# A change to a kernel

A Trainium2 kernel in raw Bass. Each change is traced through the code before it is run; then its result is given, and at the end why.

## The inputs

The reference program's inputs, by name, type and shape:

~~~text
x: float32 [6250, 256]
src: int32 [100000]
dst: int32 [100000]
L0_gnn_W: float32 [256, 256]
L0_gnn_a_l: float32 [1, 4, 64]
L0_gnn_a_r: float32 [1, 4, 64]
L0_ffn_W_gat: float32 [256, 16]
L0_ffn_att_src: float32 [4, 4]
L0_ffn_att_dst: float32 [4, 4]
L0_ffn_b_gat: float32 [16]
L0_ffn_ln_gamma: float32 [16]
L0_ffn_ln_beta: float32 [16]
L0_ffn_W1: float32 [4, 256, 512]
L0_ffn_b1: float32 [4, 512]
L0_ffn_W2: float32 [4, 512, 256]
L0_ffn_b2: float32 [4, 256]
L0_ffn_edge_index: int32 [2, 131072]
~~~

## The kernel

This version passes the check below. Parts that the changes do not touch are left out, as marked.

~~~python
import numpy as np
from contextlib import ExitStack
import concourse.bass as bass
from concourse import mybir
from concourse.alu_op_type import AluOpType as ALU
F32 = mybir.dt.float32
F16 = mybir.dt.float16
BF16 = mybir.dt.bfloat16
I32 = mybir.dt.int32
F32R = mybir.dt.float32r
ACT = mybir.ActivationFunctionType
AX_X = mybir.AxisListType.X
P = 128
LANE_BITS = 7
# ... lines 15 to 36 left out
    def wait(self, value=None):
        self.eng.wait_ge(self.sem, self.base + self.n if value is None else value)
    def enter(self, r, per_round):
        self.before, self.per_round = self.base + self.n, per_round
# ... lines 41 to 54 left out
SLOT_BITS = 17
SLOTS = 1 << (SLOT_BITS - LANE_BITS)
# ... lines 57 to 65 left out
def runs_of(bits, *layouts):
    out = []
    for b in sorted(bits, key=layouts[0].get, reverse=True):
        steps = [lay[b] for lay in layouts]
# ... lines 70 to 74 left out
def pairs(buf, offset, dims):
# ... lines 76 to 94 left out
class Sort:
    def __init__(self, nc, sems, q, ctx, tag, edges, key_dram, val_dram, n_nodes, c, psum):
        def sb(name, s, dt=F32):
            return ctx.enter_context(nc.sbuf_tensor(f"{tag}_{name}", s, dt))
        def sem(name):
            return sems.new(f"{tag}_{name}")
        self.rows = max(p for p in range(1, P + 1) if edges % p == 0 and edges // p <= SLOTS)
# ... lines 102 to 105 left out
        self.buf = [sb("code", [P, SLOTS]), sb("spare", [P, SLOTS])]
# ... lines 107 to 109 left out
        self.s_over, self.s_back, self.s_turned, self.s_half = sem("over"), sem("back"), sem("turned"), sem("half")
# ... lines 111 to 114 left out
    def codes(self, v):
# ... lines 116 to 132 left out
    def short_levels(self, v, levels, after=None):
# ... lines 134 to 147 left out
    def high_stages(self, v, k):
        n = k - SHORT - 1
        d, cur = k if k < SLOT_BITS else None, None
        for a in range(k - 1, LANE_BITS - 1, -1):
            to = (a + LANE_BITS + 1) % 2
            dst = topped(TURNED, k) if a > LANE_BITS else layout(*cut_bits(k), *kept_bits(k))
            if cur is None:
# ... lines 155 to 157 left out
                v.wait_ge(self.s_turned, 4 * n + 2)
# ... lines 159 to 166 left out
    def low_stages(self, v, k):
        n = k - SHORT - 1
        d, lay, top = k if k < SLOT_BITS else None, layout(*range(LANE_BITS), *cut_bits(k)), cut_bits(k)[-1]
        for value in range(2):
            one, _, low, high = exchange_views(self.psum, lay, self.buf[0], lay, LANE_BITS - 1, d, (top, value))
            v.wait_ge(self.s_turned, 4 * n + 3 + value)
# ... lines 173 to 179 left out
    def copy_over(self, a, n):
        a.wait_ge(self.s_turned, n * 4 + 1)
        a.activation(self.half[:, :], self.psum[:, SLOTS // 2:SLOTS], ACT.Copy).then_inc(self.s_half, 1)
    def copy_back(self, a, n):
        for value in range(2):
            a.wait_ge(self.s_turned, n * 4 + (3 + value))
            bank = self.psum[:, value * SLOTS // 2:(value + 1) * SLOTS // 2].rearrange("p (c b i) -> p c b i", b=2, i=P // 2)
            a.activation(self.half[:, value * SLOTS // 4:(value + 1) * SLOTS // 4].rearrange("p (c i) -> p c i", i=P // 2),
                         bank[:, :, 1, :], ACT.Copy).then_inc(self.s_half, 1)
    def turn_over(self, pe, n):
        pe.wait_ge(self.s_over, n + 1)
        for at in range(8):
            e = (at + 4) % 8
            last = pe.transpose(self.psum[:, e * P:(e + 1) * P], self.buf[0][:, e * P:(e + 1) * P], self.c["ident"][:, :])
            if at % 4 == 3:
                last.then_inc(self.s_turned, 1)
    def turn_back(self, pe, n):
        pe.wait_ge(self.s_back, n + 1)
        for e in range(8):
            last = pe.transpose(self.psum[:, e * P:(e + 1) * P], pairs(self.buf[1], e, [(8, P)]), self.c["ident"][:, :])
            if e % 4 == 3:
                last.then_inc(self.s_turned, 1)
# ... lines 202 to 205 left out
    def tensor(self, pe, first):
        with pe.Fori(first, LONG) as n:
            self.turn_over(pe, n)
            self.turn_back(pe, n)
class RunIndex:
    def __init__(self, nc, ctx, tag, J, n_tiles):
        def sb(name, s, dt=F32):
            return ctx.enter_context(nc.sbuf_tensor(f"{tag}_{name}", s, dt))
        T = n_tiles
        self.J, self.T = J, T
        self.col, self.newrun = sb("col", [P, J], I32), sb("newrun", [P, J], BF16)
# ... lines 217 to 220 left out
class RankTiles:
    def __init__(self, nc, ctx, n_tiles, psum):
        def sb(name, s, dt=F32):
            return ctx.enter_context(nc.sbuf_tensor(f"rank_{name}", s, dt))
# ... lines 225 to 230 left out
        self.n, self.many = sb("n", [P, T, 2]), sb("many", [P, T])
        self.first, self.last = sb("first", [P, T + 1]), sb("last", [P, T])
# ... lines 233 to 341 left out
class Runs:
    def __init__(self, sems, q, tag, index, order, tiles, c, iota):
        assert index.J == SLOTS and order.rows == P and order.cols == SLOTS
        self.index, self.J, self.q, self.c, self.code = index, index.J, q, c, order.out
# ... lines 346 to 352 left out
    def load_prior(self, a):
        a.wait_ge(self.s_sorted, self.sorted)
        for lo, hi in EVENLY:
            a.dma_start(self.prior[lo + 1:hi + 1, :].bitcast(F32), self.code[lo:hi, :]).then_inc(self.s_prior, 16)
        a.wait_ge(self.s_blank_next, 1)
        a.dma_start(self.next[0:P - 1, :], self.code[1:P, 0:1]).then_inc(self.s_prior, 16)
    def read(self, v):
        J, c, x = self.J, self.c, self.index
        code = self.code[:, :].bitcast(I32)
# ... lines 362 to 412 left out
class Spread:
    def __init__(self, nc, sems, q, ctx, tag, runs, own, own_table, width):
        def sb(name, s, dt=F32):
            return ctx.enter_context(nc.sbuf_tensor(f"{tag}_{name}", s, dt))
        def sem(name):
            return sems.new(f"{tag}_{name}")
        J = runs.J
# ... lines 420 to 459 left out
class Attend:
    RING = 3
    def __init__(self, nc, top, q, ctx, tag, runs, own_edge, carry, table, D, unit, picked):
        def sb(name, s, dt=F32):
            return ctx.enter_context(nc.sbuf_tensor(f"{tag}_{name}", s, dt))
        def sem(name):
            return top.new(f"{tag}_{name}")
        J, U, W = runs.J, unit, D + 2 * HEADS
        assert J % U == 0
        self.runs, self.own_edge, self.table, self.D, self.U, self.W, self.J = runs, own_edge, table, D, U, W, J
        self.units, self.F, self.picked = J // U, D // HEADS, picked
        self.sums = nc.dram_tensor(f"{tag}_sums", [P * J + 1, W], F32, kind="Internal").ap()
        self.nothing, self.s_nothing, self.s_blank = sb("nothing", [1, W]), sem("nothing"), sem("nothing_made")
# ... lines 473 to 480 left out
    def gpsimd(self, g):
        U, TW = self.U, self.D + HEADS
# ... lines 483 to 490 left out
    def sync(self, sp):
        U, rows = self.U, P * self.J
# ... lines 493 to 495 left out
        for u in range(self.units):
            z = u % self.RING
            sp.wait_ge(self.s_scanned, u + 1)
            sp.dma_start(sums[:, u * U:(u + 1) * U, :], self.ring[z][:, :, :]).then_inc(self.s_stored[z], 16)
        for z in range(self.RING):
            sp.wait_ge(self.s_stored[z], 16 * len(range(z, self.units, self.RING)))
        sp.wait_ge(self.s_nothing, 16)
    def begin_vector(self, v):
        U, q = self.U, self.q
# ... lines 505 to 510 left out
    def scores(self, v, u):
        U, D, F, W, runs, q = self.U, self.D, self.F, self.W, self.runs, self.q
        rows, z = self.ring[u % self.RING], u % self.RING
        high, prior = self.high[u % 2], self.high[1 - u % 2]
        new = runs.newrun[:, u * U:(u + 1) * U]
        v.wait_ge(self.s_rows[z], 16 * sum(U - self.picked[i] for i in range(z, u + 1, self.RING)))
# ... lines 517 to 523 left out
        for h in range(HEADS):
            q.step(v.tensor_tensor_scan(high[:, h, 1:U + 1], new, self.score[:, h, :], prior[:, h, U:U + 1],
                                        ALU.add, ALU.max))
        q.wait()
        q.step(v.tensor_tensor(self.drop[:, 1, :, :], high[:, :, 0:U],
                               new.unsqueeze(1).to_broadcast([P, HEADS, U]), ALU.add))
        q.step(v.tensor_tensor(self.drop[:, 0, :, :], self.score[:, :, :], high[:, :, 1:U + 1], ALU.subtract))
        q.wait()
        q.step(v.tensor_tensor(self.drop[:, 1, :, :], self.drop[:, 1, :, :], high[:, :, 1:U + 1], ALU.subtract))
        q.wait()
        v.sem_inc(self.s_drop, 1)
        q.step(v.tensor_copy(rows[:, :, D + HEADS:W], high[:, :, 1:U + 1].rearrange("p h u -> p u h")))
# ... lines 536 to 538 left out
    def weigh_first(self, v, u):
        U, D, F, q = self.U, self.D, self.F, self.q
        rows = self.ring[u % self.RING]
# ... lines 542 to 545 left out
        for a in range(0, U, step):
            b = min(a + step, U)
# ... lines 548 to 557 left out
        rows, decay = self.ring[u % self.RING], self.factor[:, 1, :, :]
# ... lines 559 to 561 left out
    def weigh_second(self, v, u):
        q, rows = self.q, self.ring[u % self.RING]
        q.eng = v
        self.scan(v, u, self.D // 4, self.D)
        q.wait()
        v.tensor_copy(self.carry[:, :], rows[:, self.U - 1, :]).then_inc(self.s_scanned, 1)
        v.wait_ge(self.s_scanned, u + 1)
    def exponents(self, a, u):
        a.wait_ge(self.s_drop, u + 1)
        a.activation(self.factor[:, :, :, :], self.drop[:, :, :, :], ACT.Exp).then_inc(self.s_exp, 1)
# ... lines 572 to 578 stand in the diff
        def sem(name):
            return ctx.enter_context(nc.semaphore(f"pick_{name}"))
# ... lines 581 to 590 stand in the diff
        self.ps_rows = [ctx.enter_context(nc.psum_tensor(f"pick_rows{i}", [P, 512], F32)) for i in range(self.BANKS)]
        self.s_att, self.s_code, self.s_turned, self.s_codes = sem("att"), sem("code"), sem("turned"), sem("codes")
        self.s_node, self.s_hot = sem("node"), sem("hot")
        self.s_kept, self.s_done = sem("kept"), sem("done")
    def place(self, nc, ctx, temps):
        def sb(name, s, dt=F32):
            return ctx.enter_context(nc.sbuf_tensor(f"pick_{name}", s, dt))
        n, S, D = self.n, self.SPAN, self.D
        self.table = sb("table", [P, 2, self.G, S * D], F32R)
        self.hot = [sb(f"hot{z}", [P, self.G, self.COLS * P], F32R) for z in range(2)]
        self.prod, self.tile = sb("prod", [P, 2, D, S]), sb("tile", [P, n])
        self.code, self.whole, self.node, self.group = [temps[:, i * n:(i + 1) * n] for i in range(4)]
    def load(self, sp):
        sp.dma_start(self.att[:, :], self.att_dram.partition_broadcast(P)).then_inc(self.s_att, 16)
    def codes_vector(self, v):
        q, n, U, D, S, G = self.q, self.n, self.U, self.D, self.SPAN, self.G
        q.eng = v
        def do(ins):
            q.step(ins)
            q.wait()
        col = self.runs.col[:, :].rearrange("p (u k) -> p u k", k=U)
        whole, node = self.whole.bitcast(I32), self.node.bitcast(I32)
# ... lines 613 to 622 stand in the diff
        q.step(v.tensor_copy(self.code, node))
        q.wait()
        do(v.tensor_scalar(self.group, self.tile[:, :], float(S), None, ALU.is_ge))
        for g in range(2, G):
            do(v.scalar_tensor_tensor(out=self.group, in0=self.tile[:, :], scalar=float(g * S), in1=self.group,
# ... lines 628 to 630 left out
        q.step(v.scalar_tensor_tensor(out=self.code, in0=self.group, scalar=float(P), in1=self.code,
                                      op0=ALU.mult, op1=ALU.add))
        q.step(v.memset(self.codes, 0.0))
        q.step(v.tensor_copy(self.first[:, :], self.c["ident"][:, 0:self.ROUND]))
# ... lines 635 to 638 left out
    def table_vector(self, v, spare):
        q, T, D, S, G = self.q, self.T, self.D, self.SPAN, self.G
# ... lines 641 to 645 left out
        rest = spare[:, 0:size].rearrange("p (g d s) -> p g d s", g=G, s=S)
        whole, high = spare[:, 0:size], spare[:, size:2 * size]
        q.step(v.memset(rest[:, G - 1, :, :], 0.0))
        q.wait()
        for g in range(G):
            lo, hi = g * S, min((g + 1) * S, T)
            q.step(v.tensor_copy(rest[:, g, :, 0:hi - lo], self.rows[:, lo:hi, 0:D].rearrange("p t d -> p d t")))
# ... lines 653 to 655 left out
        q.step(v.tensor_tensor(self.table[:, 1, :, :].rearrange("p g n -> p (g n)"), whole, high, ALU.subtract))
        q.wait()
        v.sem_inc(self.s_kept, self.BANKS)
        v.wait_ge(self.s_att, 16)
        v.wait_ge(self.s_node, 1)
# ... lines 661 to 681 stand in the diff
            last = pe.matmul(self.ps_node[:, k * P:(k + 1) * P], self.first[:, row:row + 1].to_broadcast([P, P]),
                             self.codes[:, bass.ds(at, P)], start=True, stop=True)
        return last
    def tensor(self, pe, r, slot):
        G, per = self.G, self.ROUND // self.COLS
        i, half = divmod(slot, 2)
        if half == 0:
            pe.wait_ge(self.s_hot, r * (per * G) + (i + 1) * G)
            self.nodes(pe, r * P + (i + 1) // per * P, (i + 1) % per)
        for k in range(2):
            pe.wait_ge(self.s_kept, r * self.ROUND + (slot * 2 + k + 1))
            last = self.column(pe, self.ps_rows[k], i % 2, half * 2 + k)
        return last
    def column(self, pe, bank, z, k):
        S, G, D = self.SPAN, self.G, self.D
# ... lines 697 to 705 left out
    def slots(self, s):
        first = s + s // 4
        return range(first, first + 1 + (s % 4 == 3))
    def take(self, v, slot):
        S, D = self.SPAN, self.D
        tiles = self.c["iota16"][:, 0:S].unsqueeze(1).to_broadcast([P, D, S])
        for k in range(2):
            n = slot * 2 + k
            v.scalar_tensor_tensor(out=self.prod[:, k, :, :], in0=tiles, scalar=self.tile[:, n:n + 1],
                                   in1=self.ps_rows[k][:, 0:S * D].rearrange("p (d s) -> p d s", d=D),
                                   op0=ALU.is_equal, op1=ALU.mult).then_inc(self.s_kept, 1)
    def put(self, v, att, slot):
        q, D = self.q, self.D
        q.eng = v
        chunk, half = divmod(slot, 2)
        u, first, many, i = self.chunk[chunk]
        rows = att.ring[u % att.RING]
        if half == 0 and chunk + 1 < self.chunks:
            self.hots(v, chunk + 1)
        at = first + i * self.COLS + 2 * half
        if i == 0 and half == 0 and u >= att.RING:
            v.wait_ge(att.s_stored[u % att.RING], 16 * (u // att.RING))
        v.wait_ge(self.s_kept, self.BANKS + slot * 2 + 2)
        q.step(v.tensor_reduce(rows[:, at:at + 2, 0:D], self.prod[:, :, :, :], AX_X, ALU.add))
        q.wait()
        if half and (i + 1) * self.COLS == many:
            space = self.prod[:, :, :, :].rearrange("p k d s -> p (k d s)")[:, 0:many * D]
            q.step(v.tensor_tensor(space.rearrange("p (n d) -> p n d", d=D), rows[:, first:first + many, 0:D],
                                   self.att[:, :].unsqueeze(1).to_broadcast([P, many, D]), ALU.mult))
            q.wait()
            q.step(v.tensor_reduce(rows[:, first:first + many, D:D + HEADS],
                                   space.rearrange("p (n h f) -> p n h f", n=many, h=HEADS), AX_X, ALU.add))
            q.wait()
    def end_vector(self, v):
        v.sem_inc(self.s_done, 1)
class Collect:
    SPACE = (3 + 4 * HEADS) * P
    def __init__(self, nc, top, q, ctx, tag, runs, att, acc, c, space, psum=None, stored=(), patches=None, mended=None):
        def sb(name, s, dt=F32):
            return ctx.enter_context(nc.sbuf_tensor(f"{tag}_{name}", s, dt))
        def sem(name):
            return top.new(f"{tag}_{name}")
        def ps(name):
            return ctx.enter_context(nc.psum_tensor(f"{tag}_{name}", [P, 512], F32))
        self.runs, self.att, self.acc, self.c, self.stored = runs, att, acc, c, stored
        self.patches, self.mended = patches, mended
        W = att.W
# ... lines 753 to 762 left out
        self.s_share, self.s_linked, self.s_turn, self.s_turned = sem("share"), sem("linked"), sem("turn"), sem("turned")
        self.s_sum, self.s_tail, self.s_two, self.s_scale = sem("sum"), sem("tail"), sem("two"), sem("scale")
        self.s_fixed, self.s_put, self.s_blank = sem("fixed"), sem("put"), sem("blank")
# ... lines 766 to 768 left out
        runs, att = self.runs, self.att
# ... lines 770 to 792 left out
        att, runs, c, D, q = self.att, self.runs, self.c, self.att.D, self.q
# ... lines 794 to 805 left out
        att, runs, c, D, F, W = self.att, self.runs, self.c, self.att.D, self.att.F, self.att.W
# ... lines 807 to 853 left out
    def scalar(self, a):
# ... lines 855 to 857 left out
        a.activation(self.shareT[:, :, :], self.ps_turn[:, 0:HEADS * P].rearrange("p (h q) -> p h q", h=HEADS), ACT.Copy)\
            .then_inc(self.s_turned, 1)
        a.wait_ge(self.s_two, 1)
        a.activation(self.scale[:, :, :], self.two[:, :, :], ACT.Exp).then_inc(self.s_scale, 1)
    def tensor(self, pe):
        att, c, D, F = self.att, self.c, self.att.D, self.att.F
        pe.wait_ge(self.s_spread, 1)
        for h in range(HEADS):
            pe.matmul(self.ps_high[:, h * P:(h + 1) * P], c["ones"][:, :], self.spread[:, h, :], start=True, stop=True)
        pe.matmul(self.ps_row[:, 0:P], c["ones"][:, :], self.spread[:, HEADS, :], start=True, stop=True)\
            .then_inc(self.s_seen, 1)
        pe.wait_ge(self.s_linked, 1)
        for h in range(HEADS):
            last = pe.transpose(self.ps_turn[:, h * P:(h + 1) * P], self.share[:, h, :], c["ident"][:, :])
        last.then_inc(self.s_turn, 1)
        pe.wait_ge(self.s_turned, 1)
        for h in range(HEADS):
            pe.matmul(self.ps_sum[:, h * F:(h + 1) * F], self.shareT[:, h, :], att.carry[:, h * F:(h + 1) * F],
                      start=True, stop=True)
            last = pe.matmul(self.ps_sum[:, D + h:D + h + 1], self.shareT[:, h, :], att.carry[:, D + h:D + h + 1],
                             start=True, stop=True)
        last.then_inc(self.s_sum, 1)
class Join(Collect):
    def __init__(self, nc, top, q, ctx, tag, runs, att, acc, c, space, hot):
        super().__init__(nc, top, q, ctx, tag, runs, att, acc, c, space)
        T, D = runs.T, att.D
        def sb(name, s):
            return ctx.enter_context(nc.sbuf_tensor(f"{tag}_{name}", s, F32))
# ... lines 886 to 889 left out
        self.pairs = [(i, min(i + 2, BATCH)) for i in range(0, BATCH, 2)]
# ... lines 891 to 910 left out
    def divided(self, v):
        D, F = self.att.D, self.att.F
# ... lines 913 to 922 left out
        (lo, hi), D = self.pairs[b], self.att.D
# ... lines 924 to 926 left out
        (lo, hi), D = self.pairs[b], self.att.D
# ... lines 928 to 931 left out
class Normalise:
    def tiles(self, nc, ctx, sems, tag, q, c, x_dram, w_dram, own_dram, far_dram, n_tiles):
        def sb(name, s, dt=F32):
            return ctx.enter_context(nc.sbuf_tensor(f"{tag}_{name}", s, dt))
        def sem(name):
            return sems.new(f"{tag}_{name}")
        T, D, DIM = n_tiles, w_dram.shape[1], x_dram.shape[1]
        K = DIM // P
# ... lines 940 to 1025 left out
class First(Normalise):
    AFTER_STAGE = {6: 0, 17: 1, 27: 2, 38: 3}
    AHEAD, BESIDE = 28, ((1, 4), (2, 4), (3, 4), (3, 2))
    def __init__(self, nc, sems, q, ctx, c, x_dram, w_dram, own_dram, far_dram, own, table, own_table):
        sb, sem = self.tiles(nc, ctx, sems, "np1", q, c, x_dram, w_dram, own_dram, far_dram, own.shape[1])
        def ps(name):
            return ctx.enter_context(nc.psum_tensor(f"np1_{name}", [P, 512], F32))
        self.own, self.table, self.own_table = own, table, own_table
        self.xnT, self.rows = sb("xnT", [P, 2, self.K, P]), sb("rows", [P, 2, BATCH, self.D + 2 * HEADS])
# ... lines 1035 to 1067 left out
    def figures(self, a, g, i):
# ... lines 1069 to 1071 left out
        for n in (2 * i, 2 * i + 1):
            t, done = g * BATCH + n % BATCH, g * 2 * BATCH + n
            if n == BATCH:
                a.wait_ge(self.s_sum, done)
                a.activation(self.negative[:, at], self.total[:, at], ACT.Copy, scale=-1.0 / self.DIM).then_inc(self.s_negative, 1)
# ... lines 1077 to 1094 left out
    def step_scalar(self, a, t):
# ... lines 1096 to 1100 left out
        if 1 <= t <= self.T:
# ... lines 1102 to 1104 left out
            a.activation(self.xnT[:, (t - 1) % 2, :, :],
                         self.psT[(t - 1) % 2][:, 0:K * P].rearrange("p (k n) -> p k n", k=K), ACT.Copy).then_inc(self.s_xnT, 1)
# ... lines 1107 to 1125 left out
    def project_tensor(self, pe, t):
        W = self.D + 2 * HEADS
# ... lines 1128 to 1134 left out
    def steps(self, level):
# ... lines 1136 to 1138 left out
class Middle(Normalise):
    EARLY = 4
    def __init__(self, nc, sems, q, ctx, c, col, x_dram, x_mid, w_dram, own_dram, far_dram, xnT, rows, table, own_table):
        sb, sem = self.tiles(nc, ctx, sems, "mid", q, c, x_dram, w_dram, own_dram, far_dram, col.runs.T)
        def ps(name):
            return ctx.enter_context(nc.psum_tensor(f"mid_{name}", [P, 512], F32))
        self.col, self.acc, self.x_mid = col, col.acc, x_mid
        self.xnT, self.rows, self.table, self.own_table = xnT, rows, table, own_table
# ... lines 1147 to 1149 left out
    def store(self, sp, ffn):
        TW = self.D + HEADS
# ... lines 1152 to 1170 left out
    def vector(self, v):
        q, D1, F = self.q, self.col.att.D, self.col.att.F
        q.eng = v
        for g in range(self.batches):
# ... lines 1175 to 1188 left out
            for i, (lo, hi) in enumerate(self.col.pairs):
                v.wait_ge(self.col.s_base, g * len(self.col.pairs) + i + 1)
# ... lines 1191 to 1195 left out
    def scalar(self, a):
        K, TW = self.K, self.D + HEADS
        def keep(t):
            a.wait_ge(self.s_pt, t + 1)
            a.activation(self.xnT[:, :, t * P:(t + 1) * P], self.psT[t % 2][:, 0:K * P].rearrange("p (k n) -> p k n", k=K),
                         ACT.Copy).then_inc(self.s_xnT, 1)
# ... lines 1202 to 1217 left out
    def tensor(self, pe):
        K, W, col = self.K, self.D + 2 * HEADS, self.col
        self.wait_x(pe, 0)
        for b in range(len(col.banks) - 1):
            col.base(pe, 0, b, self.x)
        pe.wait_ge(col.s_hot, 1)
        pe.wait_ge(col.s_even, 1)
        for b in range(len(col.banks)):
            if b == len(col.banks) - 1:
                col.base(pe, 0, b, self.x)
            col.fixed(pe, 0, b)
        pe.wait_ge(self.s_wcat, 1)
        def bases(g, some):
            if g < self.batches:
                if some[0] == 0:
                    self.wait_x(pe, g)
                    pe.wait_ge(col.s_hot, g + 1)
                    pe.wait_ge(self.s_added, g)
                for b in some:
                    col.base(pe, g, b, self.x)
                    col.fixed(pe, g, b)
        def project(t):
            g, i = t // BATCH, t % BATCH
            pe.wait_ge(self.s_xnT, t + 1)
            if i == 0 and g >= 2:
                pe.wait_ge(self.s_rows, g - 1)
            for k in range(K):
                last = pe.matmul(self.psH[g % 2][:, i * W:(i + 1) * W], self.xnT[:, k, t * P:(t + 1) * P], self.w[:, k, :],
                                 start=(k == 0), stop=(k == K - 1))
            if i == BATCH - 1:
                last.then_inc(self.s_ph, 1)
        for t in range(self.T):
            g, i = divmod(t, BATCH)
            if i == 0:
                bases(g + 1, range(0, 2))
            self.turn(pe, t)
            if i in (0, 2):
                bases(g + 1, range(2 + i // 2, 3 + i // 2))
            if t % BATCH:
                project(t - 1)
            if t % BATCH == BATCH - 1:
                project(t)
class Experts:
    BT, LAG = 7, 5
    HALVES = ((0, 4), (4, 7))
    PAIRS = ((0, 2), (2, 4), (4, 6), (6, 7))
    def __init__(self, nc, ctx, xnT, w1_dram, b1_dram, w2_dram, b2_dram, n_tiles):
        E, DIM, HID = w1_dram.shape
        self.E, self.DIM, self.HID, self.K, self.FT = E, DIM, HID, DIM // P, HID // P
        self.xnT, self.w1_dram, self.b1_dram, self.w2_dram, self.b2_dram = xnT, w1_dram, b1_dram, w2_dram, b2_dram
        self.rounds = n_tiles // self.BT
        assert n_tiles % self.BT == 0 and E % 2 == 0
        def sb(name, s, dt=F32):
            return ctx.enter_context(nc.sbuf_tensor(f"ffn_{name}", s, dt))
        def sem(name):
            return ctx.enter_context(nc.semaphore(f"ffn_{name}"))
        self.b1 = sb("b1", [P, E * self.FT])
        self.b2 = sb("b2", [P, E, DIM])
        self.products = nc.dram_tensor("products", [self.rounds, P, E, self.BT, DIM], F32, kind="Internal").ap()
        self.psH = [ctx.enter_context(nc.psum_tensor(f"ffn_psH{i}", [P, 512], F32)) for i in range(2)]
        self.psY = [ctx.enter_context(nc.psum_tensor(f"ffn_psY{i}", [P, 512], F32)) for i in range(2)]
        self.STEPS = E * self.FT
        self.steps = self.rounds * self.STEPS
        assert self.FT == len(self.PAIRS)
        self.s_w, self.s_step, self.s_hidden, self.s_hid, self.s_prod = sem("w"), sem("step"), sem("hidden"), sem("hid_made"), sem("prod")
# ... lines 1283 to 1291 left out
    def load_first(self, sp):
        E, K = self.E, self.K
# ... lines 1294 to 1298 left out
    def load_second(self, sp):
        E = self.E
# ... lines 1301 to 1304 left out
    def hidden(self, pe, r, s):
        FT, K, BT, HID, half = self.FT, self.K, self.BT, self.HID, self.BT * P // 2
        e, f = divmod(s, FT)
        for part in range(2):
            pe.wait_ge(self.s_hid, r * (2 * self.STEPS) + (2 * s + part + 1))
# ... lines 1310 to 1314 left out
    def product(self, pe, r, n):
        FT, DIM = self.FT, self.DIM
        e, j = divmod(n % self.STEPS, FT)
        lo, hi = self.PAIRS[j]
        pe.wait_ge(self.s_prod, r * self.STEPS + (n + 1))
        for t in range(lo, hi):
            for f in range(FT):
                last = pe.matmul(self.psY[j % 2][:, (t - lo) * DIM:(t - lo + 1) * DIM],
                                 self.hid[:, e % 2, f, t * P:(t + 1) * P], self.w2[:, e * FT + f, :],
                                 start=(f == 0), stop=(f == FT - 1))
        return last
    def tensor(self, pe, pick):
        def picks(r, slot):
            pick.tensor(pe, r, slot).then_inc(self.s_step, 1)
        pe.wait_ge(self.s_w, 16 * (self.K + 1))
        for s in range(self.STEPS):
            slots = pick.slots(s)
            if s == self.LAG:
                pe.wait_ge(self.s_w2, 16)
            if s >= self.LAG:
                self.product(pe, 0, s - self.LAG)
            for slot in slots[:-1]:
                picks(0, slot)
            self.hidden(pe, 0, s).then_inc(self.s_hidden, 1)
            picks(0, slots[-1])
        with pe.Fori(1, self.rounds) as r:
            for s in range(self.STEPS):
                slots = pick.slots(s)
                self.product(pe, r, s - self.LAG)
                picks(r, slots[0])
                self.hidden(pe, r, s).then_inc(self.s_hidden, 1)
                for slot in slots[1:]:
                    picks(r, slot)
# ... lines 1348 to 1354 stand in the diff
            a.sem_inc(s_kept, 16)
        a.wait_ge(self.s_w, 16 * (self.K + 1))
        for r in range(self.rounds):
            for s in range(self.STEPS):
                self.activate(a, r, s)
                if r or s > self.LAG:
                    self.store(a, r, s - self.LAG - 1)
                beside(r * self.STEPS + s)
    def activate(self, a, r, s):
        half = self.BT * P // 2
        e, f = divmod(s, self.FT)
        a.wait_ge(self.s_hidden, r * self.STEPS + (s + 1))
# ... lines 1367 to 1369 left out
    def store(self, a, r, n):
        e, j = divmod(n % self.STEPS, self.FT)
        if j % 2:
            (lo, hi), s_kept = self.HALVES[j // 2], self.s_kept[j // 2]
            a.wait_ge(self.s_prod, r * self.STEPS + (n + 3))
            a.dma_start(self.products[bass.ds(r + n // self.STEPS, 1), :, e, lo:hi, :].rearrange("o p t d -> (o p) t d"),
                        self.prod[:, lo:hi, :]).then_inc(s_kept, 16)
    def all_kept(self, eng):
        for s_kept in self.s_kept:
            eng.wait_ge(s_kept, 16 * self.E * self.rounds + 16)
# ... lines 1380 to 1382 left out
    def add(self, v, n):
        e, j = n // self.FT, n % self.FT
        lo, hi = self.PAIRS[j]
        if j % 2 == 0:
            v.wait_ge(self.s_kept[j // 2], 16 * e + 16)
        v.tensor_tensor(self.prod[:, lo:hi, :], self.psY[j % 2][:, 0:(hi - lo) * self.DIM].rearrange("p (t d) -> p t d", d=self.DIM),
                        self.b2[:, e % self.E, :].unsqueeze(1).to_broadcast([P, hi - lo, self.DIM]), ALU.add)\
            .then_inc(self.s_prod, 1)
    def collect_psum(self):
        return [ps[:, :] for ps in self.psH + self.psY]
    def freed_by_scalar(self, pe):
        pe.wait_ge(self.s_hid, 2 * self.rounds * self.E * self.FT + 2)
class Mix:
    R = 3
    BY_PE, ORDER = (0, 1, 2, 4), (0, 1, 3, 2, 5, 4, 6)
    PAIRS = tuple((a, min(a + 2, BATCH)) for a in range(0, BATCH, 2))
    HALVES = ((0, 4), (4, BATCH))
    def __init__(self, nc, ctx, gates, ffn, x, space, x_dram, out_dram, ident, banks, diagonals):
        rounds, _, E, B, DIM = ffn.products.shape
        assert B == BATCH
        self.T, self.E, self.DIM, self.N = rounds * B, E, DIM, out_dram.shape[0]
        self.gate, self.products, self.x_dram, self.out_dram, self.x = gates.gate, ffn.products, x_dram, out_dram, x
        self.ident, self.banks = ident, banks
        def sem(name):
            return ctx.enter_context(nc.semaphore(f"mix_{name}"))
# ... lines 1408 to 1422 left out
        z, (lo, hi) = i % self.R, self.HALVES[half]
# ... lines 1424 to 1455 left out
    def tensor(self, pe):
        E, DIM = self.E, self.DIM
        for n, i in enumerate(self.BY_PE):
            z = i % self.R
            if n >= 2:
                pe.wait_ge(self.s_v, self.done[self.BY_PE[n - 2]])
            for j, (lo, hi) in enumerate(self.PAIRS):
                if j % 2 == 0:
                    self.brought(pe, i, j // 2)
                for k in range(lo, hi):
                    m = n * BATCH + k
                    pe.wait_ge(self.s_diagonal, (m + 1) * E)
                    for e in range(E):
                        last = pe.matmul(self.bank(n, j)[:, (k - lo) * DIM:(k - lo + 1) * DIM],
                                         self.diagonal[m % len(self.diagonal)][:, e, :], self.ring[z][:, k, e, :],
                                         start=(e == 0), stop=(e == E - 1))
                    last.then_inc(self.s_tile, 1)
    def add(self, v, i):
        n = self.BY_PE.index(i)
        v.wait_ge(self.s_in, 16)
        for j, (lo, hi) in enumerate(self.PAIRS):
            v.wait_ge(self.s_tile, n * BATCH + hi)
            x = self.x[:, i * BATCH + lo:i * BATCH + hi, :]
            v.tensor_tensor(x, self.bank(n, j)[:, 0:(hi - lo) * self.DIM].rearrange("p (t d) -> p t d", d=self.DIM), x, ALU.add)\
                .then_inc(self.s_v, 1)
# ... lines 1481 to 1483 left out
        lo, hi = i * B, min((i + 1) * B, full)
# ... lines 1485 to 1495 left out
        for half, (lo, hi) in enumerate(self.HALVES):
# ... lines 1497 to 1518 left out
LIVE = P - 1
SHORT_ROUNDS, TURNING = 1, 4
GROUPS = 3
WIDE = 33
CHAINS = GROUPS * WIDE
UNIT_STEPS = 30
class ChainIndex:
    def __init__(self, nc, ctx, tag, edges, n_tiles, kept):
        def sb(name, s, dt=F32):
            return ctx.enter_context(nc.sbuf_tensor(f"{tag}_{name}", s, dt))
        self.steps = -(-edges // (LIVE * CHAINS))
        self.M, self.T, self.chunks = self.steps * LIVE, n_tiles, self.steps * CHAINS
        self.slots = self.M * CHAINS
        self.rows = P * self.chunks
        M, T = self.M, n_tiles
        self.col, self.end_lane = sb("col", [P, self.chunks + CHAINS], I32), sb("end_lane", [P, self.chunks], F16)
# ... lines 1535 to 1537 left out
class ChainRuns:
    SPLIT = (0, 96), (96, CHAINS)
    def __init__(self, nc, sems, q, ctx, tag, index, edges, flat, tiles, att, own, own_table, starts, c):
# ... lines 1541 to 1544 left out
        self.index, self.q, self.c, self.flat, self.att = index, q, c, flat, att
# ... lines 1546 to 1548 left out
        slot, spare = att.ring[2][:, :, :].rearrange("p u w -> p (u w)"), att.hot[:, :, :, :].rearrange("p b u l -> p (b u l)")
        self.code, self.colf, self.place, self.rowf, self.run_end = [slot[0:CHAINS, i * M:(i + 1) * M] for i in range(5)]
# ... lines 1551 to 1558 left out
        self.div = [ctx.enter_context(nc.sbuf_tensor(f"{tag}_div{i}", [P, x.T], F32)) for i in range(4)]
        self.div_i = ctx.enter_context(nc.sbuf_tensor(f"{tag}_div_i", [P, x.T], I32))
        self.units = nc.dram_tensor(f"{tag}_own_units", [K, GROUPS, WIDE, LIVE * HEADS], F32, kind="Internal").ap()
# ... lines 1562 to 1566 left out
        self.s_seed, self.s_filled, self.s_units = sem("seed"), sem("filled"), sem("units")
        self.s_following = sem("following")
        self.s_new, self.s_runs = sem("new_made"), sem("runs_by_group")
    def load(self, sp):
        x = self.index
        chains = self.flat[0:x.slots].rearrange("(p m) -> p m", p=CHAINS)
        for lo, hi in self.SPLIT:
            sp.dma_start(self.code[lo:hi, :], chains[lo:hi, :]).then_inc(self.s_code, 16)
        codes = self.flat[0:P * self.J].bitcast(I32).rearrange("(p j) -> p j", p=P)
        sp.dma_start(self.even, codes).then_inc(self.s_even, 16)
        for lo, hi in EVENLY:
            sp.dma_start(self.prior[lo + 1:hi + 1, :], codes[lo:hi, :]).then_inc(self.s_even, 16)
# ... lines 1579 to 1588 left out
        for lo, hi in self.SPLIT:
# ... lines 1590 to 1614 left out
    def vector(self, v):
        x, q, c, ranks = self.index, self.q, self.c, self.ranks
        M, K = x.M, x.steps
# ... lines 1618 to 1632 left out
        code = self.code.bitcast(I32)
# ... lines 1634 to 1687 left out
        whole, rest, quotient, step = [t[0:CHAINS, 0:1] for t in self.div]
# ... lines 1689 to 1728 left out
    def tensor(self, pe):
        ranks = self.ranks
        pe.wait_ge(self.s_colf, 1)
        self.turn_index(pe, 0, self.colf.rearrange("p (k l) -> p k l", k=self.index.steps))
        ranks.begin_rows(pe)
        batches = self.index.T // BATCH
        for t in range(self.index.T):
            ranks.rows(pe, 0, 0, t)
            b, k = divmod(t, BATCH)
            if t == 0:
                ranks.count_past(pe)
            elif b and k == 1:
                ranks.nexts(pe, b - 1, (b - 1) * BATCH, b * BATCH)
        ranks.nexts(pe, batches - 1, (batches - 1) * BATCH, self.index.T)
        pe.wait_ge(self.s_ends, 1)
        self.turn_index(pe, 1, self.end)
class ChainAttend:
    SUB, NSUB = 11, 3
    EARLY, LATE = range(0, 2), range(2, 3)
    def __init__(self, nc, top, q, ctx, tag, index, carry, table, D, c):
        def sb(name, s, dt=F32):
            return ctx.enter_context(nc.sbuf_tensor(f"{tag}_{name}", s, dt))
# ... lines 1751 to 1757 left out
        self.nothing, self.s_nothing, self.s_blank = sb("nothing", [1, W]), sem("nothing"), sem("nothing_made")
# ... lines 1759 to 1764 left out
        self.drop, self.both = sb("drop", [WIDE, HEADS, P]), sb("both", [WIDE, 2 * HEADS, P])
# ... lines 1766 to 1772 left out
        self.pairs = [(a, min(a + 2, self.SUB)) for a in range(0, self.SUB, 2)]
# ... lines 1774 to 1852 left out
    def begin_tensor(self, pe):
        pe.sem_inc(self.s_sum, self.NSUB * len(self.pairs))
    def bring_scores(self, pe, n, z):
        rows, D, ident = self.ring[z], self.D, self.c["ident"]
# ... lines 1857 to 1870 left out
        rows, TW, NP = self.ring[z], self.TW, len(self.pairs)
# ... lines 1872 to 1881 left out
    def begin_scalar(self, a):
        a.sem_inc(self.s_out, 2)
        a.activation(self.iota, self.c["iota16"][:, :], ACT.Copy).then_inc(self.s_iota, 1)
    def weigh(self, a, n, z):
        TW, W = self.TW, self.W
        a.wait_ge(self.s_drop, n(GROUPS, z + 1))
        a.activation(self.both[:, 0:HEADS, :], self.drop[:, :, :], ACT.Exp).then_inc(self.s_exp, 1)
        a.wait_ge(self.s_back, n(GROUPS, z + 1))
        a.activation(self.ring[z][:, :, TW:W], self.highest, ACT.Copy).then_inc(self.s_out, 1)
    def take_sums(self, a, n, z):
        rows, TW, NP = self.ring[z], self.TW, len(self.pairs)
        per = self.NSUB * NP
        for b in range(self.NSUB):
            for i, (lo, hi) in enumerate(self.pairs):
                at = (z * self.NSUB + b) * NP + i
                a.wait_ge(self.s_sum, n(GROUPS * per, at + 1 + per))
                a.activation(rows[:, b * self.SUB + lo:b * self.SUB + hi, 0:TW], self.psS[at % 2][:, 0:hi - lo, 0:TW],
                             ACT.Copy).then_inc(self.s_out, 1)
# ... lines 1900 to 1926 left out
        rows = self.ring[z]
# ... lines 1928 to 1961 left out
        rows = self.ring[z]
# ... lines 1963 to 1977 left out
def make_constants(nc, ctx):
    def sb(name, s, dt=F32):
        return ctx.enter_context(nc.sbuf_tensor(f"const_{name}", s, dt))
    c = {"iota16": sb("iota16", [P, P], F16), "each16": sb("each16", [P, P, 8], F16), "part_id": sb("part_id", [P, 1]), "ones": sb("ones", [P, P]),
         "before": sb("before", [P, P]), "after": sb("after", [P, P]), "ident": sb("ident", [P, P])}
# ... lines 1983 to 2000 left out
class Gates:
    def __init__(self, nc, ctx, acc, self_rows, own, col, bias_dram, gamma_dram, beta_dram, E, parts, space):
        T, W = acc.shape[1], HEADS * E
        def sb(name, s, dt=F32):
            return ctx.enter_context(nc.sbuf_tensor(f"gate_{name}", s, dt))
        def sem(name):
            return ctx.enter_context(nc.semaphore(f"gate_{name}"))
# ... lines 2008 to 2021 left out
        self.earlier = sb("earlier", [P, E, E])
# ... lines 2023 to 2133 left out
def gnn_moe_kernel(nc, x_dram, src, dst, W, a_l, a_r, W_gat, att_src, att_dst, b_gat, ln_gamma, ln_beta, W1, b1, W2,
                   b2, edge_index, out_dram):
    N, DIM = x_dram.shape
# ... lines 2137 to 2145 left out
    with ExitStack() as ctx:
        def sb(name, s, dt=F32, where=ctx):
            return where.enter_context(nc.sbuf_tensor(name, s, dt))
# ... lines 2149 to 2161 left out
        flat = nc.dram_tensor("e1_flat", [P * SLOTS], F32, kind="Internal").ap()
# ... lines 2163 to 2230 left out
        with ExitStack() as stage:
# ... lines 2232 to 2234 left out
            rest = chains.steps - SHORT_ROUNDS - TURNING
# ... lines 2236 to 2239 left out
            with nc.Block() as block:
# ... lines 2241 to 2322 left out
                def _(v):
# ... lines 2324 to 2353 left out
                    with v.Fori(0, rest) as r:
# ... lines 2355 to 2364 left out
                        q.leave(rest)
# ... lines 2366 to 2369 left out
        with ExitStack() as second:
# ... lines 2371 to 2374 left out
            with ExitStack() as stage:
# ... lines 2376 to 2382 left out
                ffn = Experts(nc, stage, xnT, W1, b1, W2, b2, T)
                pick = Pick(nc, stage, q, runs, rows2, att_src,
                            own[:, :, :].rearrange("p t h -> p (t h)"), c["each16"][:, :, :].rearrange("p a b -> p (a b)"),
                            c, D2, UNIT2)
                att = Attend(nc, sems, q, stage, "at2", runs, own_edge, carry, table2, D2, UNIT2, pick.counts)
                col = Collect(nc, sems, q, stage, "co2", runs, att, acc2, c,
                              spread.seed[:, :, :].rearrange("p j h -> p (j h)"), ffn.collect_psum(),
                              [(att.s_stored[z], 16 * len(range(z, att.units, att.RING))) for z in range(att.RING)] +
# ... lines 2391 to 2393 left out
                              ln_beta, W1.shape[0], (range(0, 3), range(3, 7)), spread.seed[:, :, :].rearrange("p j h -> p (j h)"))
                with ExitStack() as brief:
                    ffn.place(nc, brief)
                    pick.place(nc, brief, ffn.hid_space)
                space = sb("late_space", [P, Mix.R * BATCH * W1.shape[0] * DIM], where=stage)
                mix = Mix(nc, stage, gates, ffn, xnT[:, :, :].rearrange("p k n -> p (k n)").rearrange("p (t d) -> p t d", d=DIM),
# ... lines 2400 to 2406 stand in the diff
                    at += at % 4 == 3
                    placed[u] = (at,) + ((at + 1, at + 2), (at + 1, at + 3), (at + 2, at + 3))[at % 4]
                scored, begun, ended = [{steps[n]: u for u, steps in placed.items()} for n in range(3)]
                with nc.Block() as block:
                    @block.sync
                    def _(sp):
                        mid.load(sp)
                        pick.load(sp)
                        spread.clear_starts(sp)
                        mid.store(sp, ffn)
# ... lines 2417 to 2419 left out
                        mix.begin(sp, ffn, pick.s_done)
# ... lines 2421 to 2444 left out
                    def _(v):
# ... lines 2446 to 2453 left out
                        pick.codes_vector(v)
# ... lines 2455 to 2457 left out
                        pick.table_vector(v, ffn.prod_space)
                        ffn.begin_vector(v)
                        def picked(slot):
                            v.wait_ge(ffn.s_step, slot + 1)
                            pick.take(v, slot)
                        for i in range(ffn.steps):
                            r, s = divmod(i, ffn.STEPS)
                            first, *more = [r * pick.SLOTS + slot for slot in pick.slots(s)]
                            picked(first)
                            if i >= ffn.LAG:
                                ffn.add(v, i - ffn.LAG)
                            pick.put(v, att, first)
# ... lines 2470 to 2472 left out
                                att.scores(v, scored[i])
                            if i in begun:
                                att.weigh_first(v, begun[i])
                            if i in ended:
                                att.weigh_second(v, ended[i])
# ... lines 2478 to 2486 stand in the diff
                        att.weigh(v, last)
                        col.begin_vector(v)
                        col.vector(v)
                        gates.vector(v, 0)
                        v.sem_inc(mix.s_gates, 1)
# ... lines 2492 to 2499 left out
                    def _(a):
# ... lines 2501 to 2505 left out
                        pick.begin_scalar(a)
                        a.wait_ge(mid.s_early, 16 * mid.EARLY)
                        ffn.scalar(a, beside)
                        for i in range(ffn.steps, ffn.steps + ffn.LAG + 1):
                            ffn.store(a, 0, i - ffn.LAG - 1)
                        att.exponents(a, att.units - 1)
# ... lines 2512 to 2527 left out
                            mix.store(a, i)
                        mix.end(a)
                    @block.tensor
                    def _(pe):
                        join.tensor(pe)
# ... lines 2533 to 2540 stand in the diff
    import concourse.bacc as _bacc
    from concourse.bass_utils import run_bass_kernel_spmd as _run
    nc = _bacc.Bacc("TRN2", target_bir_lowering=False, num_devices=1)
    names = ["x", "src", "dst", "L0_gnn_W", "L0_gnn_a_l", "L0_gnn_a_r", "L0_ffn_W_gat", "L0_ffn_att_src",
             "L0_ffn_att_dst", "L0_ffn_b_gat", "L0_ffn_ln_gamma", "L0_ffn_ln_beta", "L0_ffn_W1", "L0_ffn_b1",
# ... lines 2546 to 2557 left out
~~~

## The check

Each version is built for the chip and then run in the instruction-level simulator with its race detector on. The run must end, and the outputs must be finite and agree with the reference within bounds. A version can fail by a data race, a semaphore race, a deadlock, NaN or inf, wrong values, a read of memory that it has not written, or a refusal by the build. The simulator fills memory that was never written with NaN and refuses most reads of bytes that still belong to an earlier tile. The race detector takes semaphore waits and drains, with what follows from them, as order. Queue order serves between TensorE's matmuls and transposes, except in the row-tile case below; on another engine it does not order a compute instruction's write after an earlier compute instruction's read, whatever the distance. It also counts as data races, when nothing orders them, two engines on one PSUM bank and 32-partition quadrant, reads included; two matmuls from different row tiles of one tiling mode into one bank and quadrant; and two Pool instructions in which different Q7 cores both read or both write the same 16 partitions, the cores being counted from each operand's start partition. A wait on an engine's compute instruction covers its earlier compute instructions. Most reads of SBUF or PSUM bytes last written under another tensor's name are refused, padding included.

## Change 1, to the kernel above

~~~diff
--- before.py
+++ after.py
@@ -572,7 +572,7 @@
 class Pick:
     COLS, SPAN, BANKS, ROUND = 4, 25, 2, 40
     SLOTS = ROUND // 2
-    FEW, MANY, PAIRS = 16, 20, 6
+    FEW, MANY, PAIRS, LATE = 16, 20, 6, 12
     def __init__(self, nc, ctx, q, runs, rows, att_dram, kept, codes, c, D, unit):
         def sb(name, s, dt=F32):
             return ctx.enter_context(nc.sbuf_tensor(f"pick_{name}", s, dt))
@@ -581,10 +581,11 @@
         self.units, self.U, self.D, self.T = runs.J // unit, unit, D, runs.T
         self.q, self.runs, self.rows, self.att_dram, self.c = q, runs, rows, att_dram, c
         self.counts = [self.MANY if u % 2 and u < 2 * self.PAIRS else self.FEW for u in range(self.units)]
+        self.counts[-1] += self.LATE
         self.chunk = [(u, unit - many, many, i) for u, many in enumerate(self.counts) for i in range(many // self.COLS)]
         self.n, self.chunks = sum(self.counts), len(self.chunk)
         self.G, S = -(-self.T // self.SPAN), self.SPAN
-        assert self.n == self.chunks * self.COLS and self.n % self.ROUND == 0 and self.n // self.ROUND < 8
+        assert self.n == self.chunks * self.COLS and self.n % self.ROUND == self.LATE and self.n // self.ROUND == 7
         self.lane, self.att, self.first = kept[:, 0:self.G], kept[:, self.G:self.G + D], sb("first", [P, self.ROUND], F16)
         self.codes = codes
         self.ps_node = ctx.enter_context(nc.psum_tensor("pick_node", [P, 512], F32))
@@ -613,10 +614,12 @@
         both, pairs = self.FEW + self.MANY, self.PAIRS
         for to, shift, mask in ((whole, LANE_BITS, (1 << (COL_BITS - LANE_BITS)) - 1), (node, 0, P - 1)):
             paired = to[:, 0:pairs * both].rearrange("p (u k) -> p u k", k=both)
-            rest = to[:, pairs * both:n].rearrange("p (u k) -> p u k", k=self.FEW)
+            last = n - self.counts[-1]
+            rest = to[:, pairs * both:last].rearrange("p (u k) -> p u k", k=self.FEW)
             for out, code in ((paired[:, :, 0:self.FEW], col[:, 0:2 * pairs:2, U - self.FEW:U]),
                               (paired[:, :, self.FEW:both], col[:, 1:2 * pairs:2, U - self.MANY:U]),
-                              (rest, col[:, 2 * pairs:self.units, U - self.FEW:U])):
+                              (rest, col[:, 2 * pairs:self.units - 1, U - self.FEW:U]),
+                              (to[:, last:n], col[:, self.units - 1, U - self.counts[-1]:U])):
                 q.step(v.tensor_scalar(out, code, shift, mask, ALU.logical_shift_right, ALU.bitwise_and))
         q.wait()
         q.step(v.tensor_copy(self.tile[:, :], whole))
@@ -661,21 +664,21 @@
         self.hots(v, 0)
     def begin_tensor(self, pe, s_rows, batches):
         pe.wait_ge(self.s_code, 1)
-        for i in range(self.n // self.ROUND):
+        for i in range(8):
             if i == 4:
                 pe.wait_ge(s_rows, batches)
-            lo, hi = i * self.ROUND, (i + 1) * self.ROUND
-            last = pe.transpose(self.ps_rows[i // 4][0:self.ROUND, i % 4 * P:(i % 4 + 1) * P], self.code[:, lo:hi],
+            lo, hi = i * self.ROUND, min((i + 1) * self.ROUND, self.n)
+            last = pe.transpose(self.ps_rows[i // 4][0:hi - lo, i % 4 * P:(i % 4 + 1) * P], self.code[:, lo:hi],
                                 self.c["ident"][:, :])
-            if i in (3, self.n // self.ROUND - 1):
+            if i % 4 == 3:
                 last.then_inc(self.s_turned, 1)
-        pe.wait_ge(self.s_codes, 2)
+        pe.wait_ge(self.s_codes, 3)
         self.nodes(pe, 0, 0).then_inc(self.s_node, 1)
     def begin_scalar(self, a):
-        for i, many in enumerate((4, self.n // self.ROUND - 4)):
-            a.wait_ge(self.s_turned, i + 1)
-            a.activation(self.codes[0:self.ROUND, i * 512:i * 512 + many * P], self.ps_rows[i][0:self.ROUND, 0:many * P], ACT.Copy)\
-                .then_inc(self.s_codes, 1)
+        for i, (lo, hi, rows) in enumerate(((0, 4, self.ROUND), (4, 7, self.ROUND), (7, 8, self.LATE))):
+            a.wait_ge(self.s_turned, lo // 4 + 1)
+            a.activation(self.codes[0:rows, lo * P:hi * P], self.ps_rows[lo // 4][0:rows, lo % 4 * P:(lo % 4 + hi - lo) * P],
+                         ACT.Copy).then_inc(self.s_codes, 1)
     def nodes(self, pe, at, i):
         for k in range(self.COLS):
             row = i * self.COLS + k
@@ -1348,7 +1351,7 @@
     def end_tensor(self, pe, s):
         if s == self.LAG - 4:
             self.freed_by_scalar(pe)
-        self.product(pe, self.rounds, s - self.LAG).then_inc(self.s_step, 1)
+        self.product(pe, self.rounds, s - self.LAG)
     def scalar(self, a, beside):
         a.sem_inc(self.s_hid, 2)
         for s_kept in self.s_kept:
@@ -2400,7 +2403,7 @@
                           space, x1, out_dram, c["ident"],
                           pick.ps_rows + [pick.ps_node, att.factor[:, :, :, :].rearrange("p a h u -> p (a h u)")] + ffn.psH + ffn.psY,
                           [ring[:, :, :].rearrange("p u w -> p (u w)") for ring in att.ring])
-                assert pick.n == pick.ROUND * ffn.rounds and pick.slots(ffn.STEPS - 1)[-1] == pick.SLOTS - 1
+                assert pick.LATE == 2 * (ffn.LAG + 1) and pick.slots(ffn.STEPS - 1)[-1] == pick.SLOTS - 1
                 placed = {}
                 for u in range(att.units - 1):
                     at = FIRST_UNIT + u * (ffn.steps - FIRST_UNIT - 4) // (att.units - 2)
@@ -2478,9 +2481,12 @@
                             for slot in more:
                                 picked(slot)
                                 pick.put(v, att, slot)
-                        for i in range(ffn.LAG):
-                            v.wait_ge(ffn.s_step, ffn.rounds * pick.SLOTS + i + 1)
-                            ffn.add(v, ffn.steps + i - ffn.LAG)
+                        for i in range(ffn.LAG + 1):
+                            slot = ffn.rounds * pick.SLOTS + i
+                            picked(slot)
+                            if i < ffn.LAG:
+                                ffn.add(v, ffn.steps + i - ffn.LAG)
+                            pick.put(v, att, slot)
                         last = att.units - 1
                         pick.end_vector(v)
                         att.scores(v, last)
@@ -2533,8 +2539,10 @@
                         mid.tensor(pe)
                         pick.begin_tensor(pe, mid.s_rows, mid.batches)
                         ffn.tensor(pe, pick)
-                        for s in range(ffn.LAG):
-                            ffn.end_tensor(pe, s)
+                        for s in range(ffn.LAG + 1):
+                            if s < ffn.LAG:
+                                ffn.end_tensor(pe, s)
+                            pick.tensor(pe, ffn.rounds, s).then_inc(ffn.s_step, 1)
                         col.tensor(pe)
                         mix.tensor(pe)
 def kernel(**inputs):
~~~

### Trace

1. Hunks in order.
- `LATE = 12` is a new constant.
- `counts[-1] += LATE` alters `n`, `chunks`, `chunk`, the assert, the width of `tile` and the four `temps` slices.
- `codes_vector` gets a fourth slice for the last unit in `whole` and `node`.
- `begin_tensor` does 8 transposes into `ps_rows` and waits `s_codes` 3. `begin_scalar` does three copies into `codes`.
- `end_tensor` loses its `s_step` increment.
- The assert on `pick.n` becomes one on `LATE`.
- The VectorE tail runs 6 trips of `picked` and `put`, with `add` in the first 5.
- The TensorE tail runs 6 `pick.tensor` calls that increment `s_step`.

2. Constants. `slots(STEPS-1)[-1] == 19` gives STEPS = 16, since s = 15 yields 18..19. The old n was 40·rounds, and n = 6·20 + 16·(units − 6). With units dividing J = 1024, n a multiple of 40 and below 320, units = 16, U = 64, n = 280, rounds = 7, steps = 112. The new counts end in 28, so n = 292 and chunks = 54 + 12 + 7 = 73. Then 73·4 = 292, 292 % 40 = 12, 292 // 40 = 7 and 2·(5+1) = 12. Both asserts hold.

3. `codes_vector`. `last` = 264. `rest` = `to[:, 216:264]` is 3×16 against `col[:, 12:15, 48:64]`. The new pair is `to[:, 264:292]` against `col[:, 15, 36:64]`, 28 wide on each side, and the chunk's `first` is 64 − 28 = 36. Columns 0..291 are all written before `q.wait()`. The `temps` slices now end at 1168 instead of 1120. The size of `ffn.hid_space` is in lines left out. `tile` grows by 48 bytes per partition.

4. Transposes. i = 7 has lo = 280 and hi = 292, so a [128, 12] input goes to `ps_rows[1][0:12, 384:512]`, inside one bank. It follows the `s_rows` wait at i = 4 on the same queue. `s_turned` rises at i = 3 and i = 7. The three copies wait 1, 2 and 2. The second reads bank 1 at `[0:40, 0:384]`. The third reads `[0:12, 384:512]`, exactly the bytes that i = 7 wrote, into `codes[0:12, 896:1024]`. `each16` is 128·8 = 1024 wide, so this is in bounds. Can TensorE write `ps_rows` while the third copy reads it? `pe.wait_ge(self.s_codes, 3)` precedes `nodes` and every `column`, and only ScalarE's three copies increment it. The new write lands over `v.memset(self.codes, 0.0)`. The chain is `s_code`, transposes, `s_turned`; the line that raises `s_code` is left out.

5. Tail `nodes`. For r = 7 and half 0 (slots 0, 2, 4; i = 0, 1, 2), `at` = 896 and the chunk argument is 1, 2, 3. These select rows 4..7, 8..11 and 12..15 through `first`, which is 40 wide. Chunk 70 (rows 0..3) comes from r = 6, slot 18, where `at` = 768 + 128 = 896. Rows 0..11 hold codes 280..291 from step 4. Are rows 12..127 unwritten? The memset covers all of `codes`, so they read as zeros. The chunk-73 result is never used, because `chunk + 1 < self.chunks` fails at chunk 72.

6. `s_hot`. `hots` is left out. The wait formula implies G per call, since `hots(v, 0)` alone must meet the first wait of G. Slot 0 waits 71G, met by `hots(70)` in `put` of global slot 138, now issued because 70 < 73. Slot 2 waits 72G, met by `put(140)`. Slot 4 waits 73G, met by `put(142)`. Each such `put` itself needs only `s_step` of its own slot, which TensorE raised earlier; the `add` calls ahead of it are left to step 9. Each overwrite of `ps_node` waits for the `hots` that read it. Each `hots` in `put` follows `picked(slot)`, whose increment sits on a matmul issued after `nodes`. The hot buffer index `i % 2` stays in step with the chunk parity, because 70 is even.

7. Pick's `s_kept`. It starts at 2 and each `take` adds 2. Global slot 140 waits 281 and 282; after `take(139)` the value is 2 + 280 = 282, and 281 marks its k = 0 read of `ps_rows[0]`. Slot 145 waits 280 + 10 + k + 1 = 291 and 292, met by `take(144)`. `put(145)` waits 2 + 290 + 2 = 294, which `take(145)` reaches. Each bank is rewritten only after its VectorE reader has finished.

8. The removed increment. What now orders `add` after `product`? At trip s < 5 TensorE issues product 107 + s, then the pick whose last matmul raises `s_step` to 141 + s. VectorE waits `slot + 1` = 141 + i before `add(107 + i)`. The Trainium skill, "TensorE: Matmul & The Clock Gate", states that matmuls start and end in program order, so one increment on the last is sound. The check also lets a wait on an engine's compute instruction cover its earlier compute instructions. `s_step` has one producer and ends at 146.

9. `s_prod`. Product 107 + s waits 112 + s − 5 + 1 = 108 + s. `store` waits n + 3 for add n, which implies a start value of 2, so the product needs add 105 + s, the last reader of the same `psY` bank. For s = 0 and 1 these adds lie in the main loop. For s = 2 it is add 107, behind `s_step` 141, already raised. For s = 4 it is add 109, behind 143. Add 108 waits `s_kept[0]` ≥ 448, from store 105. Add 110 waits `s_kept[1]` ≥ 448, from store 107, which needs only add 107. `freed_by_scalar` at s = 1 depends on ScalarE's last `activate`, which needs nothing from the tail. Every wait points backwards.

10. `put` for unit 15. Chunks 66..72 cover global slots 132..145. `at` runs from 36 to 36 + 24 + 2 = 62, writing up to row 63. The `s_stored[0]` wait of 80 stays at slot 132. The closing product fires at i = 6, where 28 == `many`, and uses 28·D of the 50·D in `prod`, after a `q.wait()`. `scores(v, 15)` follows and waits on `s_rows` counted with `U - picked` = 36. The gather lines in `Attend.gpsimd` are left out; the object receives `pick.counts`.

11. Handover of `table`, `hot` and `prod` to `late_space`. `end_vector` raises `s_done` from the sequencer. Is anything still in flight? It comes after `put(145)`, which ends in `q.wait()`, and after the wait for `s_step` 146, which covers all TensorE reads of `table`, `hot` and `codes`. Later TensorE users of `ps_rows` in `Mix` sit behind `col.tensor`, whose first wait is `s_spread`; its producer is left out.

12. Weighing. Shapes, asserts and four semaphore counts agree on every tail trip, and no printed line shows a fault. What remains open lies in unseen lines: the width of `hid_space` and the gather count. The riskiest new access is `add` reading `psY` without its own increment, closed by `v.wait_ge(ffn.s_step, slot + 1)` on the pick matmul issued after the product. The version is forecast to pass.

Verdict before the run: it passes the check (chance of passing: 84 in 100).

### Result

The version passed the check. It also gave the right result on a Trainium2 chip.

## Why change 1 passed

A near version failed with a data race:

~~~text
PsumBankConflict: PSUM bank conflict (core 0): Activation READ(pick_rows1) and the earlier PE WRITE(pick_rows1) both use PSUM bank 6, partitions 0-31, and nothing orders them: the earlier instruction is PE instruction #2352 and engine Activation is only synchronized with PE instructions through #2351.
Prior Instruction I-15179 :  PE Matmult out=[dt.float32@pick_rows1_set+384:[[512, 12], [1, 128]]] in=[dt.float32@const_ident_set:[[128, 128], [1, 128]], dt.float32@ffn_space_set+280:[[17152, 128], [1, 12]]] start_tensor_calc=True stop_tensor_calc=True is_transpose=True tile_size=(128, 32) tile_position=(0, 0)  update:S[pick_turned]++1
[cut]
~~~

From that version to this one:

~~~diff
--- before.py
+++ after.py
@@ -671,5 +671,5 @@
             last = pe.transpose(self.ps_rows[i // 4][0:hi - lo, i % 4 * P:(i % 4 + 1) * P], self.code[:, lo:hi],
                                 self.c["ident"][:, :])
-            if i % 4 == 3 or i == 6:
+            if i % 4 == 3:
                 last.then_inc(self.s_turned, 1)
         pe.wait_ge(self.s_codes, 3)
@@ -677,5 +677,5 @@
     def begin_scalar(self, a):
         for i, (lo, hi, rows) in enumerate(((0, 4, self.ROUND), (4, 7, self.ROUND), (7, 8, self.LATE))):
-            a.wait_ge(self.s_turned, i + 1)
+            a.wait_ge(self.s_turned, lo // 4 + 1)
             a.activation(self.codes[0:rows, lo * P:hi * P], self.ps_rows[lo // 4][0:rows, lo % 4 * P:(lo % 4 + hi - lo) * P],
                          ACT.Copy).then_inc(self.s_codes, 1)
~~~

The tightest place is the handover of `ps_rows[1]` from TensorE to ScalarE. The change adds an eighth transpose, i = 7, into `ps_rows[1][0:12, 384:512]`, the same bank as i = 4..6. The second copy reads columns 0..383 of that bank: different bytes, but the same bank and the quadrant of partitions 0-31.

The deciding rule is that two engines on one bank and quadrant must be ordered whatever the addresses. The check states it, and the Trainium skill, "PSUM — Partial Sum Buffer", says that a different address in the same bank and quadrant still collides on trn2.

In the passing version `if i % 4 == 3` increments `s_turned` only at i = 3 and i = 7, and `lo // 4 + 1` makes the copies wait for 1, 2 and 2. Both reads of `ps_rows[1]` therefore follow its last transpose.

The near version also incremented at `i == 6` and waited `i + 1`, that is 1, 2 and 3. Its second copy was released after i = 6, with i = 7 unordered. The message names that write: I-15179, output `pick_rows1_set+384` with 12 partitions, input at `+280`, PE instruction #2352, while Activation was synchronized only through #2351. The read is the second copy: the first reads `ps_rows[0]`, and the third waited for 3, which that transpose raises.

The trace in hindsight. Step 4 decided it: it counted increments at i = 3 and i = 7 against waits of 1, 2 and 2, which places both reads of `ps_rows[1]` after the last transpose. It did not ask outright whether the second copy could overlap i = 7 in one bank, the near version's fault. Step 2 inferred 16 units and U = 64; the message's `+280` and 12 partitions agree. Steps 3, 4, 6, 9, 10 and 11 rested on left-out lines or inferred start values. The pass settles the doubts on the width of `hid_space` and the gather count; the message's row of 17152 elements is that of the whole `ffn_space` tensor and does not by itself give the width of `hid_space`.

To carry over. When a change adds a TensorE write into a PSUM bank that ScalarE or VectorE reads, check that every read of that bank and quadrant is ordered against the new write (the read waits for the write, or TensorE waits for the read), even where the columns are disjoint.
